# A change to a kernel

A Trainium2 kernel in raw Bass. Each change is traced through the code before it is run; then its result is given, and at the end why.

## The reference

~~~python
import numpy as np
import jax
import jax.numpy as jnp
def _softmax(x, axis=-1):
    return jax.nn.softmax(x, axis=axis)
def _gelu(x):
    return jax.nn.gelu(x, approximate=True)
def _silu(x):
    return jax.nn.silu(x)
def _sigmoid(x):
    return jax.nn.sigmoid(x)
def _layernorm(x, axis=-1, eps=1e-05):
    m = jnp.mean(x, axis=axis, keepdims=True)
    v = jnp.var(x, axis=axis, keepdims=True)
    return (x - m) / jnp.sqrt(v + eps)
def _scatter_add(tgt, idx, src, axis=0):
    return tgt.at[idx].add(src)
def _segment_sum(src, seg, n):
    return jax.ops.segment_sum(src, seg, n)
kernel_name = 'mk_adj_resnorm_d2_adj_r2_6ed1b0'
def setup_inputs(seed: int=0):
    np.random.seed(seed)
    _w = jnp.asarray
    def _rec_inputs():
        import jax
        import jax.numpy as jnp
        _gk = jax.random.key(seed)
        x = -0.0002928 + 1 * jax.random.normal(jax.random.fold_in(_gk, 1), (8, 1024, 128), jnp.float32)
        _w = (1.0 + jnp.arange(1024, dtype=jnp.float32)) ** (-0.5)
        _w = _w / _w.mean()
        _pij = jnp.clip(0.00195312 * _w[:, None] * _w[None, :], 0.0, 1.0)
        _a = jax.random.uniform(jax.random.fold_in(_gk, 2), (1024, 1024)) < _pij
        adj = _a.astype(jnp.int32)
        return (x, adj)
    x, adj = _rec_inputs()
    def _L0_gnn_setup():
        import jax, jax.numpy as jnp
        import numpy as np
        B, N, F_IN, F_OUT = (8, 1024, 128, 128)
        key = jax.random.key(seed)
        k1, k2, k3, k4 = jax.random.split(key, 4)
        x = jax.random.normal(k1, (B, N, F_IN), dtype=jnp.float32)
        W = jax.random.normal(k2, (F_IN, F_OUT), dtype=jnp.float32) * (1.0 / np.sqrt(F_IN))
        a = jax.random.normal(k3, (2 * F_OUT, 1), dtype=jnp.float32) * (1.0 / np.sqrt(2 * F_OUT))
        adj = jax.random.randint(k4, (N, N), 0, 2, dtype=jnp.int32)
        return {'x': x, 'W': W, 'a': a, 'adj': adj}
    _L0_gnn_all = _L0_gnn_setup()
    _L0_gnn_in = {k: v for k, v in _L0_gnn_all.items() if k in ('W', 'a')}
    del _L0_gnn_all
    def _L1_gnn_setup():
        import jax, jax.numpy as jnp
        import numpy as np
        B, N, D_IN, D_OUT, H = (64, 256, 128, 128, 4)
        HD = D_OUT // H
        key = jax.random.key(seed)
        ks = jax.random.split(key, 10)
        x = jax.random.normal(ks[0], (B, N, D_IN), dtype=jnp.float32)
        adj = jax.random.randint(ks[1], (N, N), 0, 2, dtype=jnp.int32)
        adj = adj.at[jnp.arange(N), jnp.arange(N)].set(1)
        s_in = 1.0 / np.sqrt(D_IN)
        s_out = 1.0 / np.sqrt(D_OUT)
        wq = jax.random.uniform(ks[2], (D_OUT, D_IN), jnp.float32, -s_in, s_in)
        bq = jax.random.uniform(ks[3], (D_OUT,), jnp.float32, -s_in, s_in)
        wk = jax.random.uniform(ks[4], (D_OUT, D_IN), jnp.float32, -s_in, s_in)
        bk = jax.random.uniform(ks[5], (D_OUT,), jnp.float32, -s_in, s_in)
        wv = jax.random.uniform(ks[6], (D_OUT, D_IN), jnp.float32, -s_in, s_in)
        bv = jax.random.uniform(ks[7], (D_OUT,), jnp.float32, -s_in, s_in)
        wo = jax.random.uniform(ks[8], (D_OUT, D_OUT), jnp.float32, -s_out, s_out)
        bo = jax.random.uniform(ks[9], (D_OUT,), jnp.float32, -s_out, s_out)
        return {'x': x, 'adj': adj, 'wq': wq, 'bq': bq, 'wk': wk, 'bk': bk, 'wv': wv, 'bv': bv, 'wo': wo, 'bo': bo}
    _L1_gnn_all = _L1_gnn_setup()
    _L1_gnn_in = {k: v for k, v in _L1_gnn_all.items() if k in ('wq', 'bq', 'wk', 'bk', 'wv', 'bv', 'wo', 'bo')}
    del _L1_gnn_all
    return {'x': x, 'adj': adj, 'L0_gnn_W': _L0_gnn_in['W'], 'L0_gnn_a': _L0_gnn_in['a'], 'L1_gnn_wq': _L1_gnn_in['wq'], 'L1_gnn_bq': _L1_gnn_in['bq'], 'L1_gnn_wk': _L1_gnn_in['wk'], 'L1_gnn_bk': _L1_gnn_in['bk'], 'L1_gnn_wv': _L1_gnn_in['wv'], 'L1_gnn_bv': _L1_gnn_in['bv'], 'L1_gnn_wo': _L1_gnn_in['wo'], 'L1_gnn_bo': _L1_gnn_in['bo']}
def reference(x, adj, L0_gnn_W, L0_gnn_a, L1_gnn_wq, L1_gnn_bq, L1_gnn_wk, L1_gnn_bk, L1_gnn_wv, L1_gnn_bv, L1_gnn_wo, L1_gnn_bo):
    import jax
    import jax.numpy as jnp
    def _L0_gnn_ref(x, W, a, adj):
        import jax, jax.numpy as jnp
        import numpy as np
        B, N, F_IN, F_OUT = (8, 1024, 128, 128)
        h = jnp.einsum('bnf,fo->bno', x, W)
        F = W.shape[1]
        a1 = a[:F, 0]
        a2 = a[F:, 0]
        s1 = jnp.einsum('bno,o->bn', h, a1)
        s2 = jnp.einsum('bno,o->bn', h, a2)
        e = jax.nn.leaky_relu(s1[:, :, None] + s2[:, None, :], negative_slope=0.2)
        mask = adj.astype(h.dtype)[None, :, :]
        e = e + (1.0 - mask) * -1000000000.0
        attention = jax.nn.softmax(e, axis=-1)
        out = jnp.einsum('bnm,bmo->bno', attention, h)
        return out
    def _L1_gnn_ref(x, adj, wq, bq, wk, bk, wv, bv, wo, bo):
        import jax, jax.numpy as jnp
        import numpy as np
        B, N, D_IN, D_OUT, H = (64, 256, 128, 128, 4)
        HD = D_OUT // H
        b, n, _ = x.shape
        q = (x @ wq.T + bq).reshape(b, n, H, HD).transpose(0, 2, 1, 3)
        k = (x @ wk.T + bk).reshape(b, n, H, HD).transpose(0, 2, 1, 3)
        v = (x @ wv.T + bv).reshape(b, n, H, HD).transpose(0, 2, 1, 3)
        scores = jnp.einsum('bhnd,bhmd->bhnm', q, k) / jnp.sqrt(jnp.float32(HD))
        scores = jnp.where(adj[None, None] == 0, -jnp.inf, scores)
        attn = jnp.nan_to_num(jax.nn.softmax(scores, axis=-1), nan=0.0)
        out = jnp.einsum('bhnm,bhmd->bhnd', attn, v)
        out = out.transpose(0, 2, 1, 3).reshape(b, n, D_OUT)
        return out @ wo.T + bo
    x = _layernorm(x + _L0_gnn_ref(x, L0_gnn_W, L0_gnn_a, adj), axis=-1)
    x = _layernorm(x + _L1_gnn_ref(x, adj, L1_gnn_wq, L1_gnn_bq, L1_gnn_wk, L1_gnn_bk, L1_gnn_wv, L1_gnn_bv, L1_gnn_wo, L1_gnn_bo), axis=-1)
    return x
_drawn_inputs = setup_inputs
def setup_inputs(seed=0):
    import zlib
    import numpy as np
    out = dict(_drawn_inputs(seed))
    spreads = {}
    factors = {'L1_gnn_bq': 8.0, 'L1_gnn_bk': 8.0}
    for name, (base, spread) in spreads.items():
        noise = np.random.default_rng([zlib.crc32(name.encode()), seed]).standard_normal(out[name].shape)
        drawn = base * np.exp(spread * noise) if base else spread * noise
        out[name] = jnp.asarray(drawn.astype(out[name].dtype))
    for name, factor in factors.items():
        out[name] = (out[name] * factor).astype(out[name].dtype)
    return out
~~~

## The kernel

This version passes the check below. Parts that the changes do not touch are left out, as marked.

~~~python
import concourse.bass as bass
from concourse import mybir
from contextlib import ExitStack
F32 = mybir.dt.float32
BF16 = mybir.dt.bfloat16
F16 = mybir.dt.float16
I32 = mybir.dt.int32
ACT = mybir.ActivationFunctionType
ALU = mybir.AluOpType
AX = mybir.AxisListType
B, N, F = 8, 1024, 128
H, D = 4, 32
P = 128
T = N // P
HALF = 512
NH = N // HALF
U = H * T
EPS = 1e-5
SLOPE = 0.2
MASKED = -1e30
S_AHEAD = 3
TURN = 12
NP_BUF = 4
H_JOBS = [(0, 3), (3, 6), (6, 8)]
A_JOBS = 2 + len(H_JOBS) + NH
LN_LINKS = 5
class Chain:
    def __init__(self, engine, sem, start):
        self.engine, self.sem, self.at = engine, sem, start
    def __call__(self, instruction):
        instruction.then_inc(self.sem, 1)
        self.at = self.at + 1
        self.engine.wait_ge(self.sem, self.at)
def build(nc, x, adj, W, a, wq, bq, wk, bk, wv, bv, wo, bo, ident_in, out):
    ctx = ExitStack()
    with ctx:
        def sb(name, shape, dt):
            return ctx.enter_context(nc.sbuf_tensor(name, shape, dt))
        def sem(name):
            return ctx.enter_context(nc.semaphore(name))
        ident = sb("ident", [P, P], F32)
        ident16 = sb("ident16", [P, P], BF16)
        ones16 = sb("ones16", [P, P], BF16)
        w_nat = sb("w_nat", [P, 5, P], F32)
        w_t = sb("w_t", [P, 5, P], F32)
        w_aug = sb("w_aug", [P, F + 2], F32)
        wa1_bc = sb("wa1_bc", [P, P], F32)
        a12 = sb("a12", [P, 2], F32)
        bq_col = sb("bq_col", [P, 1], F32)
        bk_col = sb("bk_col", [P, 1], F32)
        bv_bc = sb("bv_bc", [P, P], F32)
        bo_bc = sb("bo_bc", [P, P], F32)
# ... lines 53 to 57 left out
        xnat = sb("xnat", [P, T, F], F32)
        xT = sb("xT", [P, N], F32)
        haug = sb("haug", [P, T, F + 1], F32)
        hsum = sb("hsum", [P, F + 1], F32)
        s12 = sb("s12", [P, T, 2], F32)
        e_s2 = sb("e_s2", [P, T], F32)
        e_s2s = sb("e_s2s", [P, T], F32)
        e_s1 = sb("e_s1", [P, N], F32)
        p0 = sb("p0", [P, T, N], F32)
        adj_in = p0[:, :, :].bitcast(I32)
        y0 = sb("y0", [P, T, F], F32)
# ... lines 69 to 74 left out
        v_nat = sb("v_nat", [P, T, F], F32)
# ... lines 76 to 78 left out
        den = sb("den", [P, 2, T], F32)
        rec1 = sb("rec1", [P, 2, T], F32)
        onat = sb("onat", [P, T, F], F32)
        oT = sb("oT", [P, N], F32)
        x1res = sb("x1res", [P, T, F], F32)
        y1 = sb("y1", [P, T, F], F32)
        stats = sb("stats", [P, 2, T, 6], F32)
        lnw = sb("lnw", [P, 2, 6, T], F32)
        half_neg = sb("half_neg", [P, T], F32)
        ps_s = [ctx.enter_context(nc.psum_tensor(f"ps_s{i}", [P, N], F32)) for i in range(2)]
        ps_o = [ctx.enter_context(nc.psum_tensor(f"ps_o{i}", [P, HALF], F32)) for i in range(2)]
        ps_ac = ctx.enter_context(nc.psum_tensor("ps_ac", [P, HALF], F32))
        ps_b = ctx.enter_context(nc.psum_tensor("ps_b", [P, HALF], F32))
        loaded = sem("loaded")
        adj_loaded = [sem(f"adj_loaded{t}") for t in range(T)]
        x_loaded = sem("x_loaded")
        stacked = [sem(f"stacked{h}") for h in range(H)]
        out_stored = sem("out_stored")
# ... lines 97 to 105 left out
        var_ready = [sem(f"var_ready{i}") for i in range(2)]
# ... lines 107 to 121 left out
        oT_evac = sem("oT_evac")
        y1_evac = sem("y1_evac")
        out_ready = sem("out_ready")
        ln_chain = [sem(f"ln_chain{i}") for i in range(2)]
        rec_chain, o_chain = sem("rec_chain"), sem("o_chain")
        s12_chain = sem("s12_chain")
        x_v = x.rearrange("b (p t) f -> b p t f", t=T)
        out_v = out.rearrange("b (p t) f -> b p t f", t=T)
        block = ctx.enter_context(nc.Block())
        def unit(b, k):
            return b * U + k + 1
        @block.sync
        def _(sync):
            nc.sync.dma_start(ident[:, :], ident_in).then_inc(loaded, 16)
            for i, w in enumerate((W, wq, wk, wv, wo)):
                nc.sync.dma_start(w_nat[:, i, :], w).then_inc(loaded, 16)
            with nc.allow_non_contiguous_dma("a few columns"):
                nc.sync.dma_start(a12[:, :], a.rearrange("(c p) o -> p (c o)", p=P)).then_inc(loaded, 16)
                nc.sync.dma_start(bq_col[:, :], bq.rearrange("(p o) -> p o", o=1)).then_inc(loaded, 16)
                nc.sync.dma_start(bk_col[:, :], bk.rearrange("(p o) -> p o", o=1)).then_inc(loaded, 16)
            nc.sync.dma_start(bv_bc[:, :], bv.partition_broadcast(P)).then_inc(loaded, 16)
            nc.sync.dma_start(bo_bc[:, :], bo.partition_broadcast(P)).then_inc(loaded, 16)
            nc.sync.dma_start(xnat[:, :, :], x_v[0]).then_inc(x_loaded, 16)
            adj_v = adj.rearrange("(p t) m -> p t m", t=T)
            for t in range(T):
# ... lines 147 to 149 left out
            def load_x(b):
                rows = x_v[held(b)]
                sync.wait_ge(y0_evac, held(len(H_JOBS) * b))
                nc.sync.dma_start(xnat[:, :, :], rows).then_inc(x_loaded, 16)
            def stack(b, h, wait_scores=True):
# ... lines 155 to 160 left out
                for r in range(4):
                    at = slice(r * D, (r + 1) * D)
                    nc.sync.dma_start(q_st[at, h, :], qk16[rows, r % 2, :]).then_inc(stacked[h], 16)
                    nc.sync.dma_start(k_st[at, h, :], qk16[rows, 2 + r // 2, :]).then_inc(stacked[h], 16)
            def store(b):
                rows, ready = out_v[held(b)], held(b + 1)
                sync.wait_ge(out_ready, ready)
                nc.sync.dma_start(rows, y1[:, :, :]).then_inc(out_stored, 16)
            def body(b, more_x, more_b):
                if more_b:
                    for h in range(H):
                        stack(b + 1, h)
                if more_x:
                    load_x(b + 3)
                store(b)
            load_x(1)
            for h in range(H):
                stack(0, h, wait_scores=False)
            load_x(2)
            with sync.Fori(0, B - 3) as b:
                body(b, True, True)
            body(B - 3, False, True)
            body(B - 2, False, True)
            body(B - 1, False, False)
            sync.wait_ge(out_stored, 16 * B)
        @block.tensor
        def _(pe):
            mm, tr = nc.tensor.matmul, nc.tensor.transpose
            def setup():
                pe.wait_ge(loaded, 16 * 11)
                for i in range(4):
                    tr(ps_b[:, i * P:(i + 1) * P], w_nat[:, i, :], ident[:, :])
                last = tr(ps_ac[:, 0:P], w_nat[:, 4, :], ident[:, :])
                last.then_inc(set_pe, 1)
                pe.wait_ge(set_act, 2)
                mm(ps_ac[:, 0:2], w_t[:, 0, :], a12[:, :], start=True, stop=True).then_inc(set_pe, 1)
            def setup_masks():
                for mt in range(T):
# ... lines 199 to 213 left out
                                  ones16[:, 0:1], start=mt == 0, stop=mt == T - 1)
                last.then_inc(set_pe, 1)
            def a_start(b, j, c_before):
                if j:
                    pe.wait_ge(a_evac, A_JOBS * b + j)
                elif c_before is not None:
                    pe.wait_ge(y1_evac, 2 * c_before)
            def a_transpose(b, j, c_before):
                a_start(b, j, c_before)
                if j == 0:
                    pe.wait_ge(x_loaded, 16 * (b + 1))
                for i in range(4):
                    last = tr(ps_ac[:, i * P:(i + 1) * P], xnat[:, 4 * j + i, :], ident[:, :])
                last.then_inc(a_job, 1)
# ... lines 228 to 310 left out
                    last = tr(ps_ac[:, i * P:(i + 1) * P], onat[:, 4 * j + i, :], ident[:, :])
                last.then_inc(c_job, 1)
            def c_project(b, j):
                if j == 0:
                    pe.wait_ge(oT_evac, 2 * (b + 1))
                else:
                    pe.wait_ge(y1_evac, 2 * b + j)
                for i in range(4):
                    t = 4 * j + i
                    last = mm(ps_ac[:, i * P:(i + 1) * P], oT[:, t * P:(t + 1) * P], w_t[:, 4, :],
                              start=True, stop=True)
                last.then_inc(c_job, 1)
            def body(b, stage_a, stage_b, next_b):
                a_done = A_JOBS * (b + 3) if stage_a else A_JOBS * B
                for s in range(TURN, TURN + U):
                    k = s + S_AHEAD
                    if s < U:
                        values(b, s)
                    elif next_b:
                        values(b + 1, s - U)
                    if k < U:
                        scores(b, k)
                    elif next_b and k < U + TURN + S_AHEAD:
                        scores(b + 1, k - U)
                    if stage_a:
                        if s in (12, 13):
                            a_transpose(b + 2, s - 12, b)
                        if s in (14, 15, 16):
                            a_h(b + 2, s - 14)
                        if s in (17, 18):
                            a_s1(b + 2, s - 17)
                        if 30 <= s < 38:
                            b1_tile(b + 2, s - 30, 2 * (b + 2))
                    if stage_b:
                        if s in (16, 17):
                            b_x1T(b + 1, s - 16, len(H_JOBS) * (b + 2))
                        if 19 <= s < 23:
                            b_qk(b + 1, s - 19)
                        if s in (23, 24):
                            b_v(b + 1, s - 23)
                    if s in (37, 38):
                        c_transpose(b, s - 37, a_done)
                    if s in (40, 41):
                        c_project(b, s - 40)
# ... lines 355 to 379 left out
                values(0, s)
                scores(0, s + S_AHEAD)
            with pe.Fori(0, B - 2) as b:
                body(b, True, True, True)
            body(B - 2, False, True, True)
            body(B - 1, False, False, False)
        @block.scalar
        def _(act):
            def setup():
                act.wait_ge(set_pe, 1)
                nc.scalar.copy(w_t[:, 0:4, :], ps_b[:, :].rearrange("p (i o) -> p i o", o=P)).then_inc(set_act, 1)
                nc.scalar.copy(w_t[:, 4, :], ps_ac[:, 0:P]).then_inc(set_act, 1)
            def setup_masks():
                for mt in range(T):
                    bank = ps_s[mt % 2][:, (mt // 2 % 2) * HALF:(mt // 2 % 2 + 1) * HALF].bitcast(BF16)
                    act.wait_ge(set_pe, 2 + mt + 1)
                    nc.scalar.copy(mask01[:, mt, :], bank).then_inc(set_act, 1)
            def a_xT(b, j):
                act.wait_ge(a_job, A_JOBS * b + j + 1)
                nc.scalar.copy(xT[:, j * HALF:(j + 1) * HALF], ps_ac[:, :]).then_inc(a_evac, 1)
# ... lines 400 to 440 left out
            def body(b, stage_a, stage_b, next_b):
                for s in range(TURN, TURN + U):
                    k = s + S_AHEAD - 1
                    if k < U:
                        exp_unit(b, k)
                    elif next_b and k < U + TURN + S_AHEAD - 1:
                        exp_unit(b + 1, k - U)
                    if stage_a:
                        if s in (12, 13):
                            a_xT(b + 2, s - 12)
                        if s in (14, 15, 16):
                            a_h(b + 2, s - 14)
                        if s == 16:
                            a_exp(b + 2)
                        if s in (17, 18):
                            a_s1(b + 2, s - 17)
                    if stage_b:
                        if s in (16, 17):
                            b_x1T(b + 1, s - 16)
                        if 19 <= s < 23:
                            b_qk(b + 1, s - 19)
                        if s in (25, 26, 27):
                            b_v(b + 1, s - 25)
                        if s == 34:
                            b_v(b + 1, 3)
                    if s in (37, 38):
                        c_oT(b, s - 37)
# ... lines 468 to 484 left out
            for k in range(TURN + S_AHEAD - 1):
                exp_unit(0, k)
            with act.Fori(0, B - 2) as b:
                body(b, True, True, True)
            body(B - 2, False, True, True)
            body(B - 1, False, False, False)
        @block.vector
        def _(dve):
            v = nc.vector
            def setup():
                v.memset(ones16[:, :], 1.0)
                v.memset(half_neg[:, :], -0.5)
                v.memset(haug[:, :, F:F + 1], 1.0)
                v.memset(vaug[:, :, :, D:D + 1], 1.0)
                dve.wait_ge(loaded, 16 * 11)
                v.tensor_copy(w_aug[:, 0:F], w_nat[:, 0, :])
                v.tensor_copy(ident16[:, :], ident[:, :]).then_inc(set_dve, 1)
                dve.wait_ge(set_pe, 2)
                v.tensor_copy(w_aug[:, F:F + 2], ps_ac[:, 0:2]).then_inc(set_dve, 1)
                dve.wait_ge(set_dve, 2)
                v.tensor_scalar(wa1_bc[:, :], ones16[:, :], w_aug[:, F:F + 1], None, ALU.mult).then_inc(set_dve, 1)
            def setup_masks():
                for t in range(T):
# ... lines 508 to 515 left out
                dve.wait_ge(set_pe, 2 + T + 1)
                v.tensor_scalar(lonely_bc[:, :], ps_s[0][:, :], 0.0, None, ALU.is_equal).then_inc(set_dve, 1)
                v.tensor_scalar(lonely[:, :], ps_s[1][:, 0:T], 0.0, None, ALU.is_equal).then_inc(set_dve, 1)
                dve.wait_ge(set_dve, 3 + T + 3)
            def a_hsum(b):
                dve.wait_ge(a_evac, A_JOBS * b + 2 + len(H_JOBS))
                v.tensor_reduce(hsum[:, :], haug[:, :, :].rearrange("p t c -> p c t"), AX.X,
                                ALU.add).then_inc(hsum_ready, 1)
            def a_weights(b, t):
                if t == 0:
                    dve.wait_ge(a_evac, A_JOBS * (b + 1))
                    dve.wait_ge(e_ready, b + 1)
                v.tensor_scalar(p0[:, t, :], e_s1[:, :], e_s2[:, t:t + 1], e_s2s[:, t:t + 1],
                                ALU.mult, ALU.max).then_inc(p0_raw, 1)
            def y0_rows(b, j):
                lo, hi = H_JOBS[j]
                sums = ps_b[:, 0:(hi - lo) * (F + 1)].rearrange("p (t c) -> p t c", c=F + 1)
                dve.wait_ge(y0_job, len(H_JOBS) * b + j + 1)
                v.reciprocal(rec0[:, lo:hi], sums[:, :, F]).then_inc(rec_chain, 1)
                dve.wait_ge(rec_chain, len(H_JOBS) * b + j + 1)
                for i, t in enumerate(range(lo, hi)):
# ... lines 537 to 544 left out
            def ln_variance(b, layer, last):
# ... lines 546 to 552 left out
                link(v.scalar_tensor_tensor(out=w[:, 3, :], in0=w[:, 1, :], scalar=0.25, in1=w[:, 1, :],
                                            op0=ALU.mult, op1=ALU.mult))
                link(v.tensor_scalar(w[:, 3, :], w[:, 3, :], EPS, None, ALU.add))
                link(v.tensor_scalar(w[:, 0, :], w[:, 0, :], 0.5, None, ALU.mult))
                v.scalar_tensor_tensor(out=w[:, 4, :], in0=w[:, 2, :], scalar=1.0 / F, in1=w[:, 3, :],
                                       op0=ALU.mult, op1=ALU.add).then_inc(var_ready[layer], 1)
            def ln_apply(b, layer, src, dst):
                dve.wait_ge(rstd_ready[layer], b + 1)
                w = lnw[:, layer]
                for t in range(T):
                    last = v.tensor_scalar(dst[:, t, :], src[:, t, :], w[:, 0, t:t + 1], w[:, 5, t:t + 1],
                                           ALU.subtract, ALU.mult)
                return last
            def x1_rows(b):
                dve.wait_ge(x1res_ready, b)
                ln_apply(b, 0, y0, x1).then_inc(x1_ready, 1)
            def qk_low(b, j):
                col = slice((j % NH) * HALF, (j % NH + 1) * HALF)
# ... lines 571 to 577 left out
            def v_rows(b, j):
# ... lines 579 to 581 left out
                v.tensor_tensor(v_nat[:, 4 * j:4 * j + 4, :], ps_b[:, :].rearrange("p (t c) -> p t c", c=F),
                                bv_bc[:, :].unsqueeze(1).to_broadcast([P, 4, F]), ALU.add).then_inc(v_evac, 1)
            def mask_unit(b, k):
                dve.wait_ge(s_ready, unit(b, k))
                if not (isinstance(b, int) and b == 0 and k < 2):
                    dve.wait_ge(p_ready, unit(b, k - 2))
                v.tensor_tensor(sm[:, k % 2, :], ps_s[k % 2][:, :], mask_add[:, k % T, :],
                                ALU.add).then_inc(s_masked, 1)
            def head_out(b, h):
                sums = ps_o[h % 2][:, 0:T * (D + 1)].rearrange("p (t c) -> p t c", c=D + 1)
                link = Chain(dve, o_chain, 2 * (H * b + h))
                dve.wait_ge(pv_done, unit(b, T * (h + 1) - 1))
                link(v.tensor_tensor(den[:, h % 2, :], sums[:, :, D], lonely[:, :], ALU.add))
                link(v.reciprocal(rec1[:, h % 2, :], den[:, h % 2, :]))
                if h == 0 and not (isinstance(b, int) and b == 0):
                    dve.wait_ge(c_job, 4 * b - 2)
                v.tensor_tensor(onat[:, :, h * D:(h + 1) * D], sums[:, :, 0:D],
                                rec1[:, h % 2, :].unsqueeze(2).to_broadcast([P, T, D]), ALU.mult).then_inc(o_evac, 1)
            def y1_rows(b, j):
                dve.wait_ge(c_job, 4 * b + 2 + j + 1)
                if j == 0:
                    dve.wait_ge(x1res_ready, b + 1)
                    dve.wait_ge(out_stored, 16 * b)
                ts = slice(4 * j, 4 * j + 4)
                v.tensor_tensor(y1[:, ts, :], ps_ac[:, :].rearrange("p (t c) -> p t c", c=F), x1res[:, ts, :],
                                ALU.add).then_inc(y1_evac, 1)
                dve.wait_ge(y1_evac, 2 * b + j + 1)
                for t in range(4 * j, 4 * j + 4):
                    last = v.bn_stats(stats[:, 1, t, :], y1[:, t, :])
                return last
            def body(b, stage_a, stage_b, next_b):
                for s in range(TURN, TURN + U):
                    k = s + S_AHEAD
# ... lines 615 to 663 left out
                if s == T - 1:
                    head_out(0, 0)
            with dve.Fori(0, B - 2) as b:
                body(b, True, True, True)
            body(B - 2, False, True, True)
            body(B - 1, False, False, False)
        @block.gpsimd
        def _(pool):
            def weights(b):
                for t in range(T):
                    pool.wait_ge(p0_raw, T * b + t + 1)
                    nc.gpsimd.tensor_tensor(p0[:, t, :], p0[:, t, :], mask01[:, t, :],
                                            ALU.mult).then_inc(p0_ready, 1)
            def rstd(b, layer):
                pool.wait_ge(var_ready[layer], b + 1)
                nc.gpsimd.tensor_tensor(lnw[:, layer, 5, :], lnw[:, layer, 4, :], half_neg[:, :],
                                        ALU.pow).then_inc(rstd_ready[layer], 1)
            def residual(b):
                pool.wait_ge(x1_ready, b + 1)
                pool.wait_ge(y1_evac, 2 * b)
                nc.gpsimd.tensor_tensor(x1res[:, :, :], x1[:, :, :],
                                        bo_bc[:, :].unsqueeze(1).to_broadcast([P, T, F]),
                                        ALU.add).then_inc(x1res_ready, 1)
            def body(b, stage_a, stage_b):
                if stage_a:
                    weights(b + 2)
                    rstd(b + 2, 0)
                if stage_b:
                    residual(b + 1)
                rstd(b, 1)
            weights(0)
            rstd(0, 0)
            residual(0)
            weights(1)
            rstd(1, 0)
            with pool.Fori(0, B - 2) as b:
                body(b, True, True)
            body(B - 2, False, True)
            body(B - 1, False, False)
_INS = ["x", "adj", "L0_gnn_W", "L0_gnn_a", "L1_gnn_wq", "L1_gnn_bq", "L1_gnn_wk", "L1_gnn_bk",
        "L1_gnn_wv", "L1_gnn_bv", "L1_gnn_wo", "L1_gnn_bo"]
def kernel(**inputs):
    import numpy as np
    import concourse.bacc as bacc
    from concourse.bass_utils import run_bass_kernel_spmd
    nc = bacc.Bacc("TRN2", target_bir_lowering=False, num_devices=1)
    arrays = {f"{n}_dram": np.ascontiguousarray(inputs[n]) for n in _INS}
    arrays["ident_dram"] = np.eye(P, dtype=np.float32)
    args = [nc.dram_tensor(n, v.shape, mybir.dt.from_np(v.dtype), kind="ExternalInput").ap()
            for n, v in arrays.items()]
    out = nc.dram_tensor("out_dram", (B, N, F), F32, kind="ExternalOutput").ap()
# ... lines 715 to 718 left out
~~~

## The check

Each version is built for the chip and then run in the instruction-level simulator with its race detector on. The run must end, and the outputs must be finite and agree with the reference within bounds. A version can fail by a data race, a semaphore race, a deadlock, NaN or inf, wrong values, a read of memory that it has not written, or a refusal by the build. The simulator fills memory that was never written with NaN and refuses most reads of bytes that still belong to an earlier tile.

## Change 1, to the kernel above

~~~diff
--- before.py
+++ after.py
@@ -23,7 +23,9 @@
 NP_BUF = 4
 H_JOBS = [(0, 3), (3, 6), (6, 8)]
 A_JOBS = 2 + len(H_JOBS) + NH
-LN_LINKS = 5
+LN_LINKS = 6
+S12_LIMIT = 32.0
+SUM_LIMIT = 2.0 ** -60
 class Chain:
     def __init__(self, engine, sem, start):
         self.engine, self.sem, self.at = engine, sem, start
@@ -31,6 +33,21 @@
         instruction.then_inc(self.sem, 1)
         self.at = self.at + 1
         self.engine.wait_ge(self.sem, self.at)
+class Steps:
+    def __init__(self, names):
+        self.before, self.total = {}, 0
+        for name in names.split():
+            name, _, dmas = name.partition("*")
+            self.before[name] = self.total
+            self.total += 16 * int(dmas) if dmas else 1
+PREP0 = Steps("x_in*1 xT xT_out h h_out s2 s2_out")
+NORM = " stats aggr eps pow norm store*1"
+TILE0 = Steps("in*2 xT xT_out s1 s1_out z lrelu bias e max neg exp pT pT_out agg rec y" + NORM)
+PREP1 = Steps("x_in*1 xT xT_out k k_out v v_out")
+HEAD = Steps("s e max some neg exp pT pT_out agg least rec rec_some o")
+TILE1 = Steps("in*2 xT xT_out q q_out bias " + " ".join(f"head{h}_{n}" for h in range(H) for n in HEAD.before)
+              + " oT oT_out proj y bo" + NORM)
+BATCH_STEPS = PREP0.total + T * TILE0.total + PREP1.total + T * TILE1.total
 def build(nc, x, adj, W, a, wq, bq, wk, bk, wv, bv, wo, bo, ident_in, out):
     ctx = ExitStack()
     with ctx:
@@ -85,6 +102,12 @@
         stats = sb("stats", [P, 2, T, 6], F32)
         lnw = sb("lnw", [P, 2, 6, T], F32)
         half_neg = sb("half_neg", [P, T], F32)
+        s12_max = sb("s12_max", [P, T, 2], F32)
+        den_min = sb("den_min", [P, T], F32)
+        poison = sb("poison", [P, T], F32)
+        safe = sb("safe", [P, 4], F32)
+        general = sb("general", [1, 1], I32)
+        col = sb("col", [P, 8], F32)
         ps_s = [ctx.enter_context(nc.psum_tensor(f"ps_s{i}", [P, N], F32)) for i in range(2)]
         ps_o = [ctx.enter_context(nc.psum_tensor(f"ps_o{i}", [P, HALF], F32)) for i in range(2)]
         ps_ac = ctx.enter_context(nc.psum_tensor("ps_ac", [P, HALF], F32))
@@ -125,11 +148,27 @@
         ln_chain = [sem(f"ln_chain{i}") for i in range(2)]
         rec_chain, o_chain = sem("rec_chain"), sem("o_chain")
         s12_chain = sem("s12_chain")
+        end_chain = sem("end_chain")
+        safe_sum = sem("safe_sum")
+        turn = sem("turn")
         x_v = x.rearrange("b (p t) f -> b p t f", t=T)
         out_v = out.rearrange("b (p t) f -> b p t f", t=T)
+        g_adj, g_z, g_e = adj_in[:, 0, :], p0[:, 1, :], p0[:, 2, :]
+        g_bias, g_p, g_pT = p0[:, 3, :], p0[:, 4, :], p0[:, 5, :]
+        g_x, g_xT, g_qT, g_o = y1[:, 0, :], y1[:, 1, :], y1[:, 2, :], y1[:, 3, :]
+        g_oT, g_y, g_wa2 = y1[:, 4, :], y1[:, 5, :], y1[:, 6, :]
+        g_h, g_s2, g_kT, g_v = y0, e_s1, oT, v_nat
         block = ctx.enter_context(nc.Block())
         def unit(b, k):
             return b * U + k + 1
+        def y1_count(b, j=0):
+            return 1 + 2 * b + j
+        def tile0(b, t):
+            return 1 + b * BATCH_STEPS + PREP0.total + t * TILE0.total
+        def prep1(b):
+            return tile0(b, T)
+        def tile1(b, t):
+            return prep1(b) + PREP1.total + t * TILE1.total
         @block.sync
         def _(sync):
             nc.sync.dma_start(ident[:, :], ident_in).then_inc(loaded, 16)
@@ -173,6 +212,27 @@
                 if more_x:
                     load_x(b + 3)
                 store(b)
+            def general_path():
+                adj_t = adj.rearrange("(p t) m -> p t m", t=T)
+                with sync.Fori(0, B) as b:
+                    xb, ob = x_v[b], out_v[b]
+                    sync.wait_ge(turn, 1 + b * BATCH_STEPS)
+                    nc.sync.dma_start(xnat[:, :, :], xb).then_inc(turn, 16)
+                    with sync.Fori(0, T) as t:
+                        sync.wait_ge(turn, tile0(b, t))
+                        nc.sync.dma_start(g_adj, adj_t[:, t, :]).then_inc(turn, 16)
+                        nc.sync.dma_start(g_x, x_v[b, :, t, :]).then_inc(turn, 16)
+                        sync.wait_ge(turn, tile0(b, t) + TILE0.before["store"])
+                        nc.sync.dma_start(out_v[b, :, t, :], g_y).then_inc(turn, 16)
+                    sync.wait_ge(turn, prep1(b))
+                    nc.sync.dma_start(xnat[:, :, :], ob).then_inc(turn, 16)
+                    with sync.Fori(0, T) as t:
+                        sync.wait_ge(turn, tile1(b, t))
+                        nc.sync.dma_start(g_adj, adj_t[:, t, :]).then_inc(turn, 16)
+                        nc.sync.dma_start(g_x, out_v[b, :, t, :]).then_inc(turn, 16)
+                        sync.wait_ge(turn, tile1(b, t) + TILE1.before["store"])
+                        nc.sync.dma_start(out_v[b, :, t, :], g_y).then_inc(turn, 16)
+                sync.wait_ge(turn, 1 + B * BATCH_STEPS)
             load_x(1)
             for h in range(H):
                 stack(0, h, wait_scores=False)
@@ -182,7 +242,11 @@
             body(B - 3, False, True)
             body(B - 2, False, True)
             body(B - 1, False, False)
-            sync.wait_ge(out_stored, 16 * B)
+            sync.wait_ge(out_stored, 1 + 16 * B)
+            sync.wait_ge(turn, 1)
+            unsafe = sync.value_load(general[0:1, 0:1])
+            with sync.If(unsafe != 0):
+                general_path()
         @block.tensor
         def _(pe):
             mm, tr = nc.tensor.matmul, nc.tensor.transpose
@@ -217,7 +281,7 @@
                 if j:
                     pe.wait_ge(a_evac, A_JOBS * b + j)
                 elif c_before is not None:
-                    pe.wait_ge(y1_evac, 2 * c_before)
+                    pe.wait_ge(y1_evac, y1_count(c_before))
             def a_transpose(b, j, c_before):
                 a_start(b, j, c_before)
                 if j == 0:
@@ -314,7 +378,7 @@
                 if j == 0:
                     pe.wait_ge(oT_evac, 2 * (b + 1))
                 else:
-                    pe.wait_ge(y1_evac, 2 * b + j)
+                    pe.wait_ge(y1_evac, y1_count(b, j))
                 for i in range(4):
                     t = 4 * j + i
                     last = mm(ps_ac[:, i * P:(i + 1) * P], oT[:, t * P:(t + 1) * P], w_t[:, 4, :],
@@ -383,6 +447,79 @@
                 body(b, True, True, True)
             body(B - 2, False, True, True)
             body(B - 1, False, False, False)
+            pe.wait_ge(end_chain, 4)
+            mm(ps_b[0:1, 0:1], safe[:, 3:4], safe[:, 2:3], start=True, stop=True).then_inc(safe_sum, 1)
+            def g_x_prep(steps, base):
+                pe.wait_ge(turn, base + steps.before["xT"])
+                for t in range(T):
+                    last = tr(ps_s[0][:, t * P:(t + 1) * P], xnat[:, t, :], ident[:, :])
+                last.then_inc(turn, 1)
+            def g_tile_start(steps, base):
+                pe.wait_ge(turn, base + steps.before["xT"])
+                tr(ps_b[:, 0:P], g_x, ident[:, :]).then_inc(turn, 1)
+            def g_rows(base, steps, name, rhs, width):
+                pe.wait_ge(turn, base + steps.before[name + "pT"])
+                for m in range(T):
+                    last = tr(ps_s[1][:, m * P:(m + 1) * P], g_p[:, m * P:(m + 1) * P], ident[:, :])
+                last.then_inc(turn, 1)
+                pe.wait_ge(turn, base + steps.before[name + "agg"])
+                for m in range(T):
+                    last = mm(ps_b[:, 0:width], g_pT[:, m * P:(m + 1) * P], rhs(m), start=m == 0, stop=m == T - 1)
+                last.then_inc(turn, 1)
+            def general_path():
+                with pe.Fori(0, B) as b:
+                    base = 1 + b * BATCH_STEPS
+                    g_x_prep(PREP0, base)
+                    pe.wait_ge(turn, base + PREP0.before["h"])
+                    for t in range(T):
+                        last = mm(ps_s[1][:, t * P:(t + 1) * P], xT[:, t * P:(t + 1) * P], w_aug[:, 0:F],
+                                  start=True, stop=True)
+                    last.then_inc(turn, 1)
+                    pe.wait_ge(turn, base + PREP0.before["s2"])
+                    pe.wait_ge(end_chain, 5)
+                    for c in range(NH):
+                        last = mm(ps_s[0][:, c * HALF:(c + 1) * HALF], g_wa2, xT[:, c * HALF:(c + 1) * HALF],
+                                  start=True, stop=True)
+                    last.then_inc(turn, 1)
+                    with pe.Fori(0, T) as t:
+                        base = tile0(b, t)
+                        g_tile_start(TILE0, base)
+                        pe.wait_ge(turn, base + TILE0.before["s1"])
+                        mm(ps_b[:, 0:1], g_xT, w_aug[:, F:F + 1], start=True, stop=True).then_inc(turn, 1)
+                        g_rows(base, TILE0, "", lambda m: g_h[:, m, :], F)
+                    base = prep1(b)
+                    g_x_prep(PREP1, base)
+                    pe.wait_ge(turn, base + PREP1.before["k"])
+                    for c in range(NH):
+                        last = mm(ps_s[1][:, c * HALF:(c + 1) * HALF], w_t[:, 2, :], xT[:, c * HALF:(c + 1) * HALF],
+                                  start=True, stop=True)
+                    last.then_inc(turn, 1)
+                    pe.wait_ge(turn, base + PREP1.before["v"])
+                    for t in range(T):
+                        last = mm(ps_s[0][:, t * P:(t + 1) * P], xT[:, t * P:(t + 1) * P], w_t[:, 3, :],
+                                  start=True, stop=True)
+                    last.then_inc(turn, 1)
+                    with pe.Fori(0, T) as t:
+                        base = tile1(b, t)
+                        g_tile_start(TILE1, base)
+                        pe.wait_ge(turn, base + TILE1.before["q"])
+                        mm(ps_b[:, 0:P], w_t[:, 1, :], g_xT, start=True, stop=True).then_inc(turn, 1)
+                        for h in range(H):
+                            rows = slice(h * D, (h + 1) * D)
+                            pe.wait_ge(turn, base + TILE1.before[f"head{h}_s"])
+                            for c in range(NH):
+                                last = mm(ps_s[0][:, c * HALF:(c + 1) * HALF], g_qT[rows, :],
+                                          g_kT[rows, c * HALF:(c + 1) * HALF], start=True, stop=True)
+                            last.then_inc(turn, 1)
+                            g_rows(base, TILE1, f"head{h}_", lambda m: g_v[:, m, h * D:(h + 1) * D], D)
+                        pe.wait_ge(turn, base + TILE1.before["oT"])
+                        tr(ps_b[:, 0:P], g_o, ident[:, :]).then_inc(turn, 1)
+                        pe.wait_ge(turn, base + TILE1.before["proj"])
+                        mm(ps_b[:, 0:P], g_oT, w_t[:, 4, :], start=True, stop=True).then_inc(turn, 1)
+            pe.wait_ge(turn, 1)
+            unsafe = pe.value_load(general[0:1, 0:1])
+            with pe.If(unsafe != 0):
+                general_path()
         @block.scalar
         def _(act):
             def setup():
@@ -488,12 +625,51 @@
                 body(b, True, True, True)
             body(B - 2, False, True, True)
             body(B - 1, False, False, False)
+            def g_step(steps, base, name, dst, src, **bias):
+                act.wait_ge(turn, base + steps.before[name])
+                if bias:
+                    nc.scalar.activation(dst, src, ACT.Identity, **bias).then_inc(turn, 1)
+                else:
+                    nc.scalar.copy(dst, src).then_inc(turn, 1)
+            def g_exp(steps, base, name, scale):
+                act.wait_ge(turn, base + steps.before[name + "exp"])
+                nc.scalar.activation(g_p, g_e, ACT.Exp, bias=col[:, 1:2], scale=scale,
+                                     accum_out=col[:, 2:3]).then_inc(turn, 1)
+                g_step(steps, base, name + "pT_out", g_pT, ps_s[1][:, :])
+            def general_path():
+                with act.Fori(0, B) as b:
+                    base = 1 + b * BATCH_STEPS
+                    g_step(PREP0, base, "xT_out", xT[:, :], ps_s[0][:, :])
+                    g_step(PREP0, base, "h_out", g_h[:, :, :], ps_s[1][:, :].rearrange("p (t c) -> p t c", c=F))
+                    g_step(PREP0, base, "s2_out", g_s2[:, :], ps_s[0][:, :])
+                    with act.Fori(0, T) as t:
+                        base = tile0(b, t)
+                        g_step(TILE0, base, "xT_out", g_xT, ps_b[:, 0:P])
+                        g_step(TILE0, base, "s1_out", col[:, 4:5], ps_b[:, 0:1])
+                        g_exp(TILE0, base, "", 1.0)
+                    base = prep1(b)
+                    g_step(PREP1, base, "xT_out", xT[:, :], ps_s[0][:, :])
+                    g_step(PREP1, base, "k_out", g_kT[:, :], ps_s[1][:, :], bias=bk_col[:, :])
+                    with act.Fori(0, T) as t:
+                        base = tile1(b, t)
+                        g_step(TILE1, base, "xT_out", g_xT, ps_b[:, 0:P])
+                        g_step(TILE1, base, "q_out", g_qT, ps_b[:, 0:P], bias=bq_col[:, :])
+                        for h in range(H):
+                            g_exp(TILE1, base, f"head{h}_", float(D) ** -0.5)
+                        g_step(TILE1, base, "oT_out", g_oT, ps_b[:, 0:P])
+            act.wait_ge(turn, 1)
+            unsafe = act.value_load(general[0:1, 0:1])
+            with act.If(unsafe != 0):
+                general_path()
         @block.vector
         def _(dve):
             v = nc.vector
             def setup():
                 v.memset(ones16[:, :], 1.0)
                 v.memset(half_neg[:, :], -0.5)
+                v.memset(s12_max[:, :, :], 0.0)
+                v.memset(den_min[:, :], 1.0).then_inc(y1_evac, 1)
+                v.memset(poison[:, :], 0.0).then_inc(out_stored, 1)
                 v.memset(haug[:, :, F:F + 1], 1.0)
                 v.memset(vaug[:, :, :, D:D + 1], 1.0)
                 dve.wait_ge(loaded, 16 * 11)
@@ -521,10 +697,16 @@
                 dve.wait_ge(a_evac, A_JOBS * b + 2 + len(H_JOBS))
                 v.tensor_reduce(hsum[:, :], haug[:, :, :].rearrange("p t c -> p c t"), AX.X,
                                 ALU.add).then_inc(hsum_ready, 1)
+            def a_guard(b):
+                link = Chain(dve, s12_chain, 2 * b)
+                link(v.tensor_tensor(s12_max[:, :, :], s12_max[:, :, :], s12[:, :, :], ALU.max))
+                link(v.scalar_tensor_tensor(out=s12_max[:, :, :], in0=s12[:, :, :], scalar=-1.0,
+                                            in1=s12_max[:, :, :], op0=ALU.mult, op1=ALU.max))
             def a_weights(b, t):
                 if t == 0:
                     dve.wait_ge(a_evac, A_JOBS * (b + 1))
                     dve.wait_ge(e_ready, b + 1)
+                    a_guard(b)
                 v.tensor_scalar(p0[:, t, :], e_s1[:, :], e_s2[:, t:t + 1], e_s2s[:, t:t + 1],
                                 ALU.mult, ALU.max).then_inc(p0_raw, 1)
             def y0_rows(b, j):
@@ -556,6 +738,9 @@
                 link(v.tensor_scalar(w[:, 0, :], w[:, 0, :], 0.5, None, ALU.mult))
                 v.scalar_tensor_tensor(out=w[:, 4, :], in0=w[:, 2, :], scalar=1.0 / F, in1=w[:, 3, :],
                                        op0=ALU.mult, op1=ALU.add).then_inc(var_ready[layer], 1)
+                dve.wait_ge(var_ready[layer], b + 1)
+                link(v.scalar_tensor_tensor(out=poison[:, :], in0=w[:, 4, :], scalar=0.0, in1=poison[:, :],
+                                            op0=ALU.mult, op1=ALU.add))
             def ln_apply(b, layer, src, dst):
                 dve.wait_ge(rstd_ready[layer], b + 1)
                 w = lnw[:, layer]
@@ -589,10 +774,13 @@
                                 ALU.add).then_inc(s_masked, 1)
             def head_out(b, h):
                 sums = ps_o[h % 2][:, 0:T * (D + 1)].rearrange("p (t c) -> p t c", c=D + 1)
-                link = Chain(dve, o_chain, 2 * (H * b + h))
+                link = Chain(dve, o_chain, 4 * (H * b + h))
                 dve.wait_ge(pv_done, unit(b, T * (h + 1) - 1))
                 link(v.tensor_tensor(den[:, h % 2, :], sums[:, :, D], lonely[:, :], ALU.add))
                 link(v.reciprocal(rec1[:, h % 2, :], den[:, h % 2, :]))
+                link(v.tensor_tensor(den_min[:, :], den_min[:, :], den[:, h % 2, :], ALU.min))
+                link(v.scalar_tensor_tensor(out=poison[:, :], in0=den[:, h % 2, :], scalar=0.0, in1=poison[:, :],
+                                            op0=ALU.mult, op1=ALU.add))
                 if h == 0 and not (isinstance(b, int) and b == 0):
                     dve.wait_ge(c_job, 4 * b - 2)
                 v.tensor_tensor(onat[:, :, h * D:(h + 1) * D], sums[:, :, 0:D],
@@ -601,11 +789,11 @@
                 dve.wait_ge(c_job, 4 * b + 2 + j + 1)
                 if j == 0:
                     dve.wait_ge(x1res_ready, b + 1)
-                    dve.wait_ge(out_stored, 16 * b)
+                    dve.wait_ge(out_stored, 1 + 16 * b)
                 ts = slice(4 * j, 4 * j + 4)
                 v.tensor_tensor(y1[:, ts, :], ps_ac[:, :].rearrange("p (t c) -> p t c", c=F), x1res[:, ts, :],
                                 ALU.add).then_inc(y1_evac, 1)
-                dve.wait_ge(y1_evac, 2 * b + j + 1)
+                dve.wait_ge(y1_evac, y1_count(b, j + 1))
                 for t in range(4 * j, 4 * j + 4):
                     last = v.bn_stats(stats[:, 1, t, :], y1[:, t, :])
                 return last
@@ -667,6 +855,99 @@
                 body(b, True, True, True)
             body(B - 2, False, True, True)
             body(B - 1, False, False, False)
+            link = Chain(dve, end_chain, 0)
+            dve.wait_ge(s12_chain, 2 * B)
+            v.tensor_reduce(safe[:, 0:1], s12_max[:, :, :].rearrange("p t c -> p (t c)"), AX.X, ALU.max)
+            v.tensor_scalar(poison[:, :], poison[:, :], 0.0, None, ALU.is_equal)
+            link(v.tensor_scalar(den_min[:, :], den_min[:, :], SUM_LIMIT, None, ALU.is_ge))
+            link(v.tensor_tensor(den_min[:, :], den_min[:, :], poison[:, :], ALU.mult))
+            v.memset(safe[:, 2:3], 1.0)
+            link(v.tensor_reduce(safe[:, 1:2], den_min[:, :], AX.X, ALU.min))
+            link(v.scalar_tensor_tensor(out=safe[:, 3:4], in0=safe[:, 0:1], scalar=S12_LIMIT,
+                                        in1=safe[:, 1:2], op0=ALU.is_le, op1=ALU.mult))
+            dve.wait_ge(safe_sum, 1)
+            v.tensor_scalar(general[0:1, 0:1], ps_b[0:1, 0:1], float(P), None, ALU.is_equal).then_inc(turn, 1)
+            def g_step(steps, base, name):
+                dve.wait_ge(turn, base + steps.before[name])
+            def g_norm(steps, base):
+                g_step(steps, base, "stats")
+                v.bn_stats(stats[:, 0, 0, :], g_y).then_inc(turn, 1)
+                g_step(steps, base, "aggr")
+                v.memset(col[:, 7:8], 0.0)
+                v.bn_aggr(col[:, 5:7], stats[:, 0, 0, :]).then_inc(turn, 1)
+                g_step(steps, base, "eps")
+                v.tensor_scalar(col[:, 7:8], col[:, 6:7], EPS, None, ALU.add).then_inc(turn, 1)
+                g_step(steps, base, "norm")
+                v.tensor_scalar(g_y, g_y, col[:, 5:6], col[:, 7:8], ALU.subtract, ALU.mult).then_inc(turn, 1)
+            def g_max(steps, base, name, scale):
+                g_step(steps, base, name + "max")
+                v.tensor_reduce(col[:, 0:1], g_e, AX.X, ALU.max).then_inc(turn, 1)
+                if name:
+                    g_step(steps, base, name + "some")
+                    v.tensor_scalar(col[:, 3:4], col[:, 0:1], 0.5 * MASKED, None, ALU.is_gt).then_inc(turn, 1)
+                g_step(steps, base, name + "neg")
+                if name:
+                    v.scalar_tensor_tensor(out=col[:, 1:2], in0=col[:, 0:1], scalar=-scale, in1=col[:, 3:4],
+                                           op0=ALU.mult, op1=ALU.mult).then_inc(turn, 1)
+                else:
+                    v.tensor_scalar(col[:, 1:2], col[:, 0:1], -scale, None, ALU.mult).then_inc(turn, 1)
+            def g_layer0_tile(b, t):
+                base = tile0(b, t)
+                g_step(TILE0, base, "z")
+                v.tensor_scalar(g_z, g_s2[:, :], col[:, 4:5], None, ALU.add).then_inc(turn, 1)
+                g_step(TILE0, base, "lrelu")
+                v.scalar_tensor_tensor(out=g_z, in0=g_z, scalar=SLOPE, in1=g_z, op0=ALU.mult,
+                                       op1=ALU.max).then_inc(turn, 1)
+                g_step(TILE0, base, "bias")
+                v.tensor_scalar(g_bias, g_adj, 1.0, 1e9, ALU.subtract, ALU.mult).then_inc(turn, 1)
+                g_step(TILE0, base, "e")
+                v.tensor_tensor(g_e, g_z, g_bias, ALU.add).then_inc(turn, 1)
+                g_max(TILE0, base, "", 1.0)
+                g_step(TILE0, base, "rec")
+                v.reciprocal(col[:, 2:3], col[:, 2:3]).then_inc(turn, 1)
+                g_step(TILE0, base, "y")
+                v.scalar_tensor_tensor(out=g_y, in0=ps_b[:, 0:F], scalar=col[:, 2:3], in1=g_x,
+                                       op0=ALU.mult, op1=ALU.add).then_inc(turn, 1)
+                g_norm(TILE0, base)
+            def g_layer1_tile(b, t):
+                base = tile1(b, t)
+                g_step(TILE1, base, "bias")
+                v.tensor_scalar(g_bias, g_adj, 0.0, MASKED, ALU.is_equal, ALU.mult).then_inc(turn, 1)
+                for h in range(H):
+                    name = f"head{h}_"
+                    g_step(TILE1, base, name + "e")
+                    v.tensor_tensor(g_e, ps_s[0][:, :], g_bias, ALU.add).then_inc(turn, 1)
+                    g_max(TILE1, base, name, float(D) ** -0.5)
+                    g_step(TILE1, base, name + "least")
+                    v.tensor_scalar(col[:, 2:3], col[:, 2:3], 0.5, None, ALU.max).then_inc(turn, 1)
+                    g_step(TILE1, base, name + "rec")
+                    v.reciprocal(col[:, 2:3], col[:, 2:3]).then_inc(turn, 1)
+                    g_step(TILE1, base, name + "rec_some")
+                    v.tensor_tensor(col[:, 2:3], col[:, 2:3], col[:, 3:4], ALU.mult).then_inc(turn, 1)
+                    g_step(TILE1, base, name + "o")
+                    v.tensor_scalar(g_o[:, h * D:(h + 1) * D], ps_b[:, 0:D], col[:, 2:3], None,
+                                    ALU.mult).then_inc(turn, 1)
+                g_step(TILE1, base, "y")
+                v.tensor_tensor(g_y, ps_b[:, 0:F], g_x, ALU.add).then_inc(turn, 1)
+                g_step(TILE1, base, "bo")
+                v.tensor_tensor(g_y, g_y, bo_bc[:, :], ALU.add).then_inc(turn, 1)
+                g_norm(TILE1, base)
+            def general_path():
+                dve.wait_ge(out_stored, 1 + 16 * B)
+                v.tensor_scalar(g_wa2, ones16[:, :], w_aug[:, F + 1:F + 2], None, ALU.mult).then_inc(end_chain, 1)
+                dve.wait_ge(end_chain, 5)
+                with dve.Fori(0, B) as b:
+                    with dve.Fori(0, T) as t:
+                        g_layer0_tile(b, t)
+                    g_step(PREP1, prep1(b), "v_out")
+                    v.tensor_tensor(g_v[:, :, :], ps_s[0][:, :].rearrange("p (t c) -> p t c", c=F),
+                                    bv_bc[:, :].unsqueeze(1).to_broadcast([P, T, F]), ALU.add).then_inc(turn, 1)
+                    with dve.Fori(0, T) as t:
+                        g_layer1_tile(b, t)
+            dve.wait_ge(turn, 1)
+            unsafe = dve.value_load(general[0:1, 0:1])
+            with dve.If(unsafe != 0):
+                general_path()
         @block.gpsimd
         def _(pool):
             def weights(b):
@@ -680,7 +961,7 @@
                                         ALU.pow).then_inc(rstd_ready[layer], 1)
             def residual(b):
                 pool.wait_ge(x1_ready, b + 1)
-                pool.wait_ge(y1_evac, 2 * b)
+                pool.wait_ge(y1_evac, y1_count(b))
                 nc.gpsimd.tensor_tensor(x1res[:, :, :], x1[:, :, :],
                                         bo_bc[:, :].unsqueeze(1).to_broadcast([P, T, F]),
                                         ALU.add).then_inc(x1res_ready, 1)
@@ -700,6 +981,19 @@
                 body(b, True, True)
             body(B - 2, False, True)
             body(B - 1, False, False)
+            def g_pow(steps, base):
+                pool.wait_ge(turn, base + steps.before["pow"])
+                nc.gpsimd.tensor_tensor(col[:, 7:8], col[:, 7:8], half_neg[:, 0:1], ALU.pow).then_inc(turn, 1)
+            def general_path():
+                with pool.Fori(0, B) as b:
+                    with pool.Fori(0, T) as t:
+                        g_pow(TILE0, tile0(b, t))
+                    with pool.Fori(0, T) as t:
+                        g_pow(TILE1, tile1(b, t))
+            pool.wait_ge(turn, 1)
+            unsafe = pool.value_load(general[0:1, 0:1])
+            with pool.If(unsafe != 0):
+                general_path()
 _INS = ["x", "adj", "L0_gnn_W", "L0_gnn_a", "L1_gnn_wq", "L1_gnn_bq", "L1_gnn_wk", "L1_gnn_bk",
         "L1_gnn_wv", "L1_gnn_bv", "L1_gnn_wo", "L1_gnn_bo"]
 def kernel(**inputs):
~~~

### Trace

1. Hunks in diff order.
- Constants: `LN_LINKS` goes from 5 to 6, and `S12_LIMIT` and `SUM_LIMIT` are new.
- `Steps` and the step tables: counts for one semaphore, `turn`.
- New SBUF: `s12_max`, `den_min`, `poison`, `safe`, `general`, `col`.
- New semaphores `end_chain`, `safe_sum`, `turn`; `g_*` views alias `p0`, `y1`, `y0`, `e_s1`, `oT`, `v_nat`.
- `sync`: a `general_path` of DMAs; the final wait becomes `1 + 16 * B`.
- `pe`: `y1_evac` waits use `y1_count`; a 1x1 matmul goes into `ps_b`; a general path is added.
- `act`: a general path.
- `dve`: three memsets, two of them raising `y1_evac` and `out_stored`; `a_guard`; poison and minimum links; the final decision; a general path.
- `pool`: an offset wait and a general path.

2. Offsets. `v.memset(den_min[:, :], 1.0).then_inc(y1_evac, 1)` adds 1, and `y1_count(b, j)` is 1 + 2b + j. For b = 0 residual waits for 1, for b = 3 it waits for 7, and for b = 7 it waits for 15. Each is the old count plus one. `out_stored` gets 1 from DVE, then 16 per store, and `dve.wait_ge(out_stored, 1 + 16 * b)` at b = 0 is met by DVE's own memset, because store(0) waits for `out_ready`, which comes later. The final 129 needs all eight stores. All printed waits carry the offset.

3. Chain counts. `head_out` now makes four links and starts at `4 * (H * b + h)`, so h = 1 at b = 0 starts at 4. `ln_variance` gains one link after the `var_ready` wait, and `LN_LINKS` is 6. Its first lines are left out; the constant and the added link move by one together. `a_guard` makes two links from 2b, ending at 16, and the end waits for `2 * B`. Any other user of `s12_chain` would sit in a left-out line, and none is printed.

4. Does ACT overwrite `s12` while `a_guard` reads it? `a_guard(b)` precedes `p0_raw` of the same batch on DVE, and its links are waited for. `p0_raw` leads to Pool's `p0_ready`. The writer's own waits are in `a_h`, left out, and the next batch's writes come a turn later. Nothing printed breaks the order.

5. First writes. `s12_max`, `den_min` and `poison` are memset in `setup`. `safe[:, 2:3]` is memset before link 3, `safe[:, 0:1]` is written before link 1, and column 1 is written by link 3. Does link 4 read column 0 stale? The `Chain` waits after links 1 to 3 cover earlier DVE work, since the Trainium skill's PSUM page calls the VectorE queue strict FIFO. PE waits `end_chain` 4, and there are exactly four links. `safe` is fully ordered for the matmul.

6. The decision. `safe[:, 3:4]` is (s12 maximum <= 32) times the minimum of the ok flags. The PE product with a column of ones sums this over 128 partitions, giving 128 exactly when every partition is safe.
Then `v.tensor_scalar(general[0:1, 0:1], ps_b[0:1, 0:1], float(P), None, ALU.is_equal)` writes 1 when the sum is 128. Each engine does `with sync.If(unsafe != 0): general_path()` or its like. So the general path runs when the inputs are safe, the opposite of what the name `unsafe` says.

7. Are the check's inputs safe? Entries of `h` are about unit size, and `a` is scaled by 1/16, so s1 and s2 are about 0.7 in spread and their extremes are far below 32. Layer-1 scores use layer-normalised rows with projections of moderate size, so sums of exponentials stay far above 2^-60; lonely rows get 1 through `lonely`. `poison` stays 0 and its equality test gives 1. The sum is 128, `general` is 1, and the general path overwrites the output.
That alone is harmless if the general path computes the reference, so it must be traced.

8. Turn counts. `PREP0` is 16 + 6 = 22. `TILE0` is 32 + 16 + 5 + 16 = 69. `PREP1` is 22. `HEAD` is 13, so `TILE1` is 32 + 5 + 52 + 5 + 5 + 16 = 115. A batch is 22 + 552 + 22 + 920 = 1516, and the end value is 1 + 12128.
Every name has one owner: in `TILE0`, xT, s1, pT, agg on PE; xT_out, s1_out, exp, pT_out on ACT; z, lrelu, bias, e, max, neg, rec, y and the norm steps on DVE; pow on Pool; in and store on SP. `TILE1` and the preps also close. The wait for xT is base + 32, which needs both input DMAs in full. No cycle appears.

9. Buffer reuse. The general path starts after `turn` is 1; SP has waited for `out_stored` 129 before loading `xnat` or `g_adj`, and DVE waits for it before writing `g_wa2`. PE waits `end_chain` 5 before reading `g_wa2`. The `g_*` slices of `p0` and `y1` are disjoint. `ps_b` is written by PE and read by ACT or DVE one `turn` step at a time, so banks do not collide. Row slices at 0, 32, 64, 96 are legal tile positions for the score matmuls.

10. Node order in the general path. `x_v = x.rearrange("b (p t) f -> b p t f", t=T)` puts node p*8 + t at partition p, slot t. `g_x_prep` does `tr(ps_s[0][:, t * P:(t + 1) * P], xnat[:, t, :], ident[:, :])`, and ACT copies `ps_s[0]` straight into `xT`. Column t*128 + p of `xT` is therefore node p*8 + t. Column 1 is node 8; column 128 is node 1.
`g_s2` comes from `g_wa2` and `xT` with the same columns, so it is in that permuted order. `g_h[:, m, :]` holds node q*8 + m at partition q, and `g_rows` transposes `g_p[:, m * P:(m + 1) * P]`, also the permuted order. These three agree.

11. Is the adjacency permuted too? `adj_t = adj.rearrange("(p t) m -> p t m", t=T)` splits rows only, and `nc.sync.dma_start(g_adj, adj_t[:, t, :])` loads columns m in natural order. `v.tensor_scalar(g_bias, g_adj, 1.0, 1e9, ALU.subtract, ALU.mult)` keeps that order, and `v.tensor_tensor(g_e, g_z, g_bias, ALU.add)` adds index by index. At column 1 the score is of node 8 and the mask is of node 1; at column 128 they are node 1 and node 128. Only a few columns, such as 0 and 1023, agree. No printed line reorders either side.

12. Layer 1 repeats it: `g_kT` takes columns from `xT` in permuted order, `g_bias` is `is_equal` on the natural-order `g_adj`, and `g_v[:, m, :]` is permuted. With a sparse random `adj`, a row with neighbours attends to the wrong nodes. Layer norm follows, so the error stays of order one.

13. Could it show as NaN instead? A lonely row in layer 1 has maximum -1e30, `some` 0, exponent of a huge negative number, sum 0, and `ALU.max` with 0.5 keeps the reciprocal finite. In layer 0 the row maximum is subtracted. The variance has EPS. The results stay finite.

14. Weighing. Steps 2 to 5 and 8 to 9 close without a race or a hang on the printed lines; the riskiest there is `turn` mixing DMA and engine increments, serialised step by step. Certain on every schedule is the pair from steps 6 and 11: the inverted test sends safe inputs into the general path, whose mask columns are in another node order than its scores. The forecast is finite outputs that differ from the reference.

Verdict before the run: it gives wrong values (chance of passing: 6 in 100).

### Result

The version gave wrong values.

~~~text
output 0 (8, 1024, 128): relative error 7.821e-01 (under 2e-2 is asked for); farthest at (3, 847, 6): 2.034588098526001 for -2.8967738151550293
~~~

## Trying a fix

Steps 6, 10, 11 and 12 found it: relative error 7.821e-01, with 2.0346 for -2.8968 at (3, 847, 6), fits the inverted `general` test plus masks in natural node order. A repair needs the opposite test and both `g_bias` writes in the order of `xT`'s columns.

~~~diff
--- before.py
+++ after.py
@@ -867,5 +867,5 @@
                                         in1=safe[:, 1:2], op0=ALU.is_le, op1=ALU.mult))
             dve.wait_ge(safe_sum, 1)
-            v.tensor_scalar(general[0:1, 0:1], ps_b[0:1, 0:1], float(P), None, ALU.is_equal).then_inc(turn, 1)
+            v.tensor_scalar(general[0:1, 0:1], ps_b[0:1, 0:1], float(P), None, ALU.not_equal).then_inc(turn, 1)
             def g_step(steps, base, name):
                 dve.wait_ge(turn, base + steps.before[name])
@@ -900,5 +900,6 @@
                                        op1=ALU.max).then_inc(turn, 1)
                 g_step(TILE0, base, "bias")
-                v.tensor_scalar(g_bias, g_adj, 1.0, 1e9, ALU.subtract, ALU.mult).then_inc(turn, 1)
+                v.tensor_scalar(g_bias.rearrange("p (t q) -> p t q", t=T), g_adj.rearrange("p (q t) -> p t q", t=T),
+                                1.0, 1e9, ALU.subtract, ALU.mult).then_inc(turn, 1)
                 g_step(TILE0, base, "e")
                 v.tensor_tensor(g_e, g_z, g_bias, ALU.add).then_inc(turn, 1)
@@ -913,5 +914,6 @@
                 base = tile1(b, t)
                 g_step(TILE1, base, "bias")
-                v.tensor_scalar(g_bias, g_adj, 0.0, MASKED, ALU.is_equal, ALU.mult).then_inc(turn, 1)
+                v.tensor_scalar(g_bias.rearrange("p (t q) -> p t q", t=T), g_adj.rearrange("p (q t) -> p t q", t=T),
+                                0.0, MASKED, ALU.is_equal, ALU.mult).then_inc(turn, 1)
                 for h in range(H):
                     name = f"head{h}_"
~~~

A sum of 128 now gives `general` 0, so the checked inputs keep the first path's output; any other sum selects the general path. There, column t * 128 + q of `g_bias` takes adjacency column q * 8 + t, matching `g_s2`, `g_kT` and the values. No semaphore count or buffer changes. The risks are a refused access pattern in the build and a fault in the first path that the overwritten output hid; both look small. Chance of passing: 90 in 100.

The patched version passed the check.

The run confirms that the patched version agrees with the reference; it was not run on a chip. The patch cures both faults and keeps the guard and the general path. If the sum is 128, as the trace estimates, the check skips that path, so the two `g_bias` hunks rest on the index arithmetic. No hunk was tested alone. "the checked inputs keep the first path's output" is therefore an estimate, since no message prints the sum.

## Why change 1 failed

A mask must share its scores' column order, and a fallback must be selected whenever the guard fails. Both rules come from the code. Before the change there was one path for every input: no guard could choose another, and the general path's scores and masks did not exist. The index arithmetic holds on a chip as well, so a chip would be harmed (not run).

The trace in hindsight. Steps 6, 10, 11 and 12 decided it, and they hold. The step counts 22, 69, 22, 115, 1516 and 12128 recount correctly. The first run's wrong values fit the forecast that safe inputs enter the general path, though no message prints `general`. The inverted test by itself does not make values wrong: it exposes the mask order, and a general path with matching orders would give the right output. It is still a fault of selection, because unsafe inputs would keep the first path's output. The pass of the patched version does not separate the two faults. Step 3 on `ln_variance` and step 4 on the writer of `s12` rested on left-out lines, and step 7 was an estimate of input sizes.

To carry over. When a change adds a second path that combines a separately loaded mask with scores built from a rearranged tensor, write out the node held at a few columns of each operand, and work out which value of the guard selects the path.
